# A change to a kernel

A Trainium2 kernel in raw Bass. Each change is traced through the code before it is run; then its result is given, and at the end why.

## The inputs

From the reference program:

~~~python
kernel_name = 'mk_seq_postln_d4_jaxref_r8_9bddb6'
~~~

The reference program's inputs, by name, type and shape:

~~~text
L0_attn_x: float32 [4, 512, 128]
L0_attn_W_attn: float32 [128, 384]
L0_attn_b_attn: float32 [384]
L0_attn_W_proj: float32 [128, 128]
L0_attn_b_proj: float32 [128]
L0_ffn_wqkv: float32 [2, 128, 1536]
L0_ffn_q_scale: float32 [2, 64]
L0_ffn_k_scale: float32 [2, 64]
L0_ffn_wo: float32 [2, 512, 128]
L0_ffn_ln_g: float32 [2, 128]
L0_ffn_ln_b: float32 [2, 128]
L0_ffn_w1: float32 [2, 128, 682]
L0_ffn_b1: float32 [2, 682]
L0_ffn_w2: float32 [2, 341, 128]
L0_ffn_b2: float32 [2, 128]
L1_attn_Wq: float32 [128, 128]
L1_attn_Wk: float32 [128, 128]
L1_attn_Wv: float32 [128, 128]
L1_attn_u: float32 [16, 8]
L1_attn_v: float32 [16, 8]
L1_attn_Wo: float32 [128, 128]
L1_attn_bo: float32 [128]
L1_ffn_Wg: float32 [8, 128]
L1_ffn_W1: float32 [8, 256, 128]
L1_ffn_W2: float32 [8, 256, 128]
L1_ffn_W3: float32 [8, 128, 256]
L2_attn_Wq: float32 [128, 128]
L2_attn_bq: float32 [128]
L2_attn_Wk: float32 [128, 128]
L2_attn_bk: float32 [128]
L2_attn_Wv: float32 [128, 128]
L2_attn_bv: float32 [128]
L2_attn_Wo: float32 [128, 128]
L2_attn_bo: float32 [128]
L2_ffn_w1_w: float32 [512, 128]
L2_ffn_w1_s: float32 [512]
L2_ffn_w2_w: float32 [512, 128]
L2_ffn_w2_s: float32 [512]
L2_ffn_h1_w: float32 [512, 512]
L2_ffn_h1_s: float32 [512]
L2_ffn_h2_w: float32 [512, 512]
L2_ffn_h2_s: float32 [512]
L2_ffn_w3_w: float32 [128, 512]
L2_ffn_w3_s: float32 [128]
L3_attn_Wq: float32 [1024, 128]
L3_attn_Wk: float32 [1024, 128]
L3_attn_Wv: float32 [1024, 128]
L3_attn_Wo: float32 [128, 1024]
L3_attn_bo: float32 [128]
L3_attn_rel_k_table: float32 [33, 64]
L3_attn_rel_v_table: float32 [33, 64]
L3_ffn_w_gate: float32 [16, 128]
L3_ffn_w1_e: float32 [16, 64, 128]
L3_ffn_w3_e: float32 [16, 64, 128]
L3_ffn_w2_e: float32 [16, 128, 64]
L3_ffn_w1_s: float32 [128, 128]
L3_ffn_w3_s: float32 [128, 128]
L3_ffn_w2_s: float32 [128, 128]
~~~

## The kernel

This version passes the check below. Parts that the changes do not touch are left out, as marked.

~~~python
import numpy as np
import concourse.bass as bass
from concourse import mybir
F32 = mybir.dt.float32
BF = mybir.dt.bfloat16
U32 = mybir.dt.uint32
ALU = mybir.AluOpType
ACT = mybir.ActivationFunctionType
AX = mybir.AxisListType.X
NB, NT, T = 4, 4, 512
NEG = -1e30
R8 = 1 / float(np.sqrt(np.float32(8.0)))
# ... lines 13 to 31 left out
    at, out = 0, {}
# ... lines 33 to 50 left out
    ca, sa = np.concatenate([cos, cos], 1), np.concatenate([-sin, sin], 1)
# ... lines 52 to 91 left out
    for n, sp in enumerate(parts(slopes)):
        al[2 * n], al[2 * n + 1] = sp[:, None], sp[:, None]
        ar[2 * n], ar[2 * n + 1] = 256 * (jj // 256), jj % 256
    for n, sp in enumerate(parts(-(slopes[:, None] * jj[None].astype(f)))):
# ... lines 96 to 126 left out
    wq, wk = v["L1_attn_Wq"], v["L1_attn_Wk"]
# ... lines 128 to 176 left out
        src = cb if r == "cb" else o
# ... lines 178 to 185 left out
        self.sem, self.name, self.per = sem, name, per
        self.begin = {k: base + per * i for i, k in enumerate(keys)}
    def at(self, key, part=None):
        if key not in self.begin:
# ... lines 190 to 194 left out
    def wait_ge(self, signal, *key, part=None):
        value = signal.at(key, part) if signal else 0
        if value and self.seen.get(signal.name, 0) < value:
            self.engine.wait_ge(signal.sem, value)
            self.seen[signal.name] = value
class Turns:
    def __init__(self, plan, n, freed_by):
        self.slot, self.before = {}, {}
        held, i = [(None,)] * n, 0
        for step in plan:
            if step[0] in freed_by:
                self.slot[step], self.before[step] = i % n, held[i % n]
                by = freed_by[step[0]]
                held[i % n] = (by, *step[1:]) if isinstance(by, Signal) else by(*step[1:])
                i += 1
    def freed(self, *step):
        return self.before[step]
class Core:
    def __init__(self, nc, A, out):
# ... lines 214 to 216 left out
        sb = lambda n, s, d=F32: self.enter(nc.sbuf_tensor(n, s, d))
# ... lines 218 to 221 left out
        self.XT = sb("XT", [128, NB, 516])
        self.XK = sb("XK", [128, NB, T])
        self.YB = sb("YB", [128, 2, T])
        self.ST = sb("ST", [128, 2, 64])
        self.words = 28100
        self.AR = sb("AR", [128, self.words])
        self.PS = self.enter(nc.psum_tensor("PS", [128, 8, 512], F32))
        self.bank = [self.PS[:, i, :] for i in range(8)]
        self.W = {}
# ... lines 231 to 278 left out
def normalise_vector(e, w, vs, ss, key, y, st, dst):
    for q in range(NT):
        i = e.bn_stats(st[:, 6 * q:6 * q + 6], y[:, 128 * q:128 * q + 128])
    i.then_inc(vs.sem, 1)
    at = vs.per - 5
    w.wait_ge(vs, *key, part=at + 1)
    for q in range(NT):
        i = e.bn_aggr(st[:, 24 + 2 * q:26 + 2 * q], st[:, 6 * q:6 * q + 6])
    i.then_inc(vs.sem, 1)
    w.wait_ge(vs, *key, part=at + 2)
    e.tensor_scalar_add(st[:, 32:36], st[:, 25:32:2], 1e-5).then_inc(vs.sem, 1)
    w.wait_ge(ss, *key)
    e.reciprocal(st[:, 40:44], st[:, 36:40]).then_inc(vs.sem, 1)
    w.wait_ge(vs, *key, part=at + 4)
    for q in range(NT):
        i = e.tensor_scalar(dst[:, 128 * q:128 * q + 128], y[:, 128 * q:128 * q + 128],
                            st[:, 24 + 2 * q:25 + 2 * q], st[:, 40 + q:41 + q], ALU.subtract, ALU.mult)
    i.then_inc(vs.sem, 1)
def normalise_scalar(e, w, vs, ss, key, st):
    w.wait_ge(vs, *key, part=vs.per - 2)
    e.activation(st[:, 36:40], st[:, 32:36], ACT.Sqrt).then_inc(ss.sem, 1)
# ... lines 300 to 305 left out
        self.C = C
        self.plan = [("pad",)] + [("turn", b) for b in range(NB)]
        self.parts = {"t": {"turn": 1}, "v": {"pad": 1, "turn": 1}}
        self.S = C.flags(self.plan, self.parts)
# ... lines 310 to 316 left out
        C, S = self.C, self.S
# ... lines 318 to 326 left out
        C, load = self.C, self.load
# ... lines 328 to 332 left out
class Paired:
    def __init__(self, C, kind):
        self.C, self.kind = C, kind
        nc, W = C.nc, C.W
        C.used = 0
# ... lines 338 to 341 left out
        self.PARTS = [bf(128, 768, 3) for _ in range(2)]
        self.FT, self.RST = [cv(128, 512) for _ in range(2)], [cv(128, 512) for _ in range(2)]
# ... lines 344 to 346 left out
        self.MB, self.MR = [bf(16, 192, 3) for _ in range(2)], cv(16, 128)
        self.OG = [[cv(128, 512) for _ in range(4)] for _ in range(2)]
        self.on, self.OT, self.RD = cv(128, 512), cv(128, 512), cv(128, 4, 16)
# ... lines 350 to 357 left out
        self.plan = self.order()
# ... lines 359 to 366 left out
        S = self.S = C.flags(self.plan, self.parts)
# ... lines 368 to 375 left out
        splits = [s for s in self.plan if s[0] in ("sa", "sb")]
        freed = {k: S[n] for k, n in (("sa", "v_sa"), ("sb", "g_sb"))}
        stored = lambda b, x: (S["y_store", x], b)
        self.ft, self.rst = Turns(splits, 2, freed), Turns(splits, 2, freed)
        self.pt = Turns(splits, 2, {"sa": stored, "sb": stored})
        self.slots = Turns(self.plan, 3, {"scores": S["v_scores"], "turned": S["s_turned"]})
        self.seven = Turns(self.plan, 1, {"lin": S["v_lin"], "rows": S["s_rows"], "value": S["v_value"], "piece": S["v_piece"],
                                          "proj": S["v_proj"], "turnx": S["s_turnx"]})
    def order(self):
        D, N = 12, 80
        plan, post = [("init",)], []
        def split(b, x):
            return [("lin", b, x), ("sb" if b else "sa", b, x)]
        plan += split(0, 1) + split(0, 0) + [("fetch", k) for k in range(4)]
        for t in range(N + D + 3):
            m = t - D
            b, at = t // 20, t % 20
# ... lines 393 to 423 left out
        for step in self.plan:
            if step[0] in self.parts["t"]:
                self.on_tensor(e, w, step)
    def on_tensor(self, e, w, step):
        C, S, W, M0 = self.C, self.S, self.C.W, self.M0
        kind, key = step[0], step[1:]
        b7, b6 = C.bank[7], C.bank[6]
        if kind in self.seven_kinds:
# ... lines 432 to 453 left out
            e.transpose(b7[0:16, 0:128], self.NM[k % 2].rearrange("p r a q -> p (r a q)"), C.ident).then_inc(S["t_rows"].sem, 1)
# ... lines 455 to 471 left out
        elif kind == "group":
# ... lines 473 to 479 left out
            for j in range(4):
                r, p = j // 2, j % 2
                at, a = ((5 * k + p, 0), (5 * k + 2 + p, 128), (5 * k + 4, 256 * p), (5 * k + 2 + p, 0))[kb]
# ... lines 483 to 501 left out
            i.then_inc(S["t_proj"].sem, 1)
# ... lines 503 to 505 left out
            i.then_inc(S["t_proj"].sem, 1)
# ... lines 507 to 510 left out
    seven_kinds = ("lin", "rows", "value", "piece", "proj", "turnx")
    def vector(self, e, w):
        for step in self.plan:
            if step[0] in self.parts["v"]:
                self.on_vector(e, w, step)
    def on_vector(self, e, w, step):
        C, S = self.C, self.S
        kind, key = step[0], step[1:]
        b7 = C.bank[7]
# ... lines 520 to 528 left out
        elif kind == "lin":
            b, x = key
            sp = ("sb" if b else "sa", b, x)
# ... lines 532 to 543 left out
            e.tensor_tensor(r, self.FT[self.ft.slot[step]], p[:, 0, :], ALU.subtract).then_inc(S["v_sa"].sem, 1)
            w.wait_ge(S["s_sa"], *key)
            e.tensor_tensor(p[:, 2, :], r, p[:, 1, :], ALU.subtract).then_inc(S["v_sa"].sem, 1)
        elif kind == "scores":
            k, f = key[0] // 5, key[0] % 5
            s = self.slots.slot[step]
            nm, src = self.NM[k % 2], C.PS[:, 2 * s:2 * s + 2, :]
# ... lines 551 to 560 left out
        elif kind == "value":
            b, = key
            dst, src = self.VP[b % 2].rearrange("p (k h) c -> p k h c", k=4), b7.rearrange("p (k h c) -> p k h c", k=4, h=16)
# ... lines 564 to 568 left out
            i.then_inc(S["v_value"].sem, 1)
        elif kind == "piece":
            b, q = key
            vp, rq = S["v_piece"], self.RD[:, q, :]
            o4 = b7.rearrange("p (h c) -> p h c", h=16)
# ... lines 574 to 584 left out
            e.tensor_tensor(y, y, b7, ALU.add).then_inc(S["v_proj"].sem, 1)
# ... lines 586 to 590 left out
        for step in self.plan:
# ... lines 592 to 594 left out
        C, S = self.C, self.S
        kind, key = step[0], step[1:]
        b7, b6 = C.bank[7], C.bank[6]
# ... lines 598 to 601 left out
            e.activation(p[:, 0, :], self.FT[self.ft.slot[step]], ACT.Copy).then_inc(S["s_sa"].sem, 1)
            w.wait_ge(S["v_sa"], *key, part=1)
            e.activation(p[:, 1, :], r, ACT.Copy).then_inc(S["s_sa"].sem, 1)
# ... lines 605 to 608 left out
            e.activation(self.MF[k % 2], b7[0:16, 0:128], ACT.Copy).then_inc(S["s_rows"].sem, 1)
# ... lines 610 to 626 left out
            e.activation(self.OT, b7, ACT.Copy).then_inc(S["s_proj"].sem, 1)
# ... lines 628 to 632 left out
            e.activation(C.XT[:, b, 0:512], b7, ACT.Copy).then_inc(S["s_turnx"].sem, 1)
    def gpsimd(self, e, w):
        for step in self.plan:
            if step[0] in self.parts["g"]:
                self.on_gpsimd(e, w, step)
    def on_gpsimd(self, e, w, step):
        C, S = self.C, self.S
        kind, key = step[0], step[1:]
# ... lines 641 to 643 left out
            i.then_inc(S["g_init"].sem, 1)
# ... lines 645 to 676 left out
        elif kind == "proj":
            b, = key
            w.wait_ge(S["v_fin"], b - 2)
            e.tensor_tensor(C.YB[:, b % 2, :].rearrange("p (q c) -> p q c", q=4), C.XK[:, b, :].rearrange("p (q c) -> p q c", q=4),
                            self.bo.unsqueeze(1).broadcast_to((128, 4, 128)), ALU.add).then_inc(S["g_proj"].sem, 1)
    def sync(self, e, w, weights):
        C, S = self.C, self.S
        for step in self.plan:
            kind, key = step[0], step[1:]
            if kind == "init" and self.kind == 2:
                w.wait_ge(S["g_init"])
                for _, KS in self.CK:
                    for r in range(2):
                        e.dma_start(KS[64 * r + 48:64 * r + 57], C.A["ar"].unsqueeze(1).broadcast_to((9, 2, 512))).then_inc(S["y_ar"].sem, 16)
            elif kind == "weights":
                weights(e, w)
            elif kind in ("sa", "sb"):
                b, x = key
                p, st = self.PARTS[self.pt.slot[step]], S["y_store", x]
# ... lines 696 to 698 left out
                w.wait_ge(S["v_sa" if kind == "sa" else "g_sb"], *key)
                if x:
                    e.dma_start(z[:, 0:3, :], p[:, 0:3, :]).then_inc(st.sem, 16)
                    e.dma_start(z[:, 3:5, :], p[:, 0:2, :]).then_inc(st.sem, 16)
                    e.dma_start(z[:, 5:6, :], p[:, 0:1, :]).then_inc(st.sem, 16)
                else:
                    for n, a, c in ((0, 0, 3), (1, 3, 2), (2, 5, 1)):
                        e.dma_start(z[:, a:a + c, :], p[:, n:n + 1, :].broadcast_to((128, c, 512))).then_inc(st.sem, 16)
            elif kind == "fetch":
# ... lines 708 to 710 left out
                w.wait_ge(S["g_init"])
                w.wait_ge(S["y_ar"])
                w.wait_ge(S["t_turned"], 5 * (k - 5) + 4)
                for x in (1, 0):
                    z = self.SP[b % 2][x].rearrange("(r i) -> r i", r=48)
                    w.wait_ge(S["y_store", x], b)
# ... lines 717 to 733 left out
class Shifted:
    FIRST = (((0, 3, 0),), ((0, 2, 0), (0, 0, 384)), ((0, 1, 0), (1, 2, 256)), ((1, 0, 0),), ((1, 1, 0), (1, 3, 384)))
    SECOND = (((0, 0, 0),), ((0, 1, 0), (1, 0, 384)), ((0, 2, 0), (1, 1, 256)), ((1, 3, 0),), ((1, 2, 0), (0, 3, 384)))
    def __init__(self, C):
        self.C = C
        W = C.W
        C.used = 0
# ... lines 741 to 750 left out
        self.PARTS = [cv(128, 768).bitcast(BF).rearrange("p (a i) -> p a i", a=3) for _ in range(2)]
        self.FT, self.RST, self.LO = [cv(128, 512) for _ in range(2)], [cv(128, 512) for _ in range(2)], cv(128, 512)
        self.vp = cv(128, 64, 32)
        self.PT = [cv(128, 2, 512) for _ in range(6)]
        self.MB = [cv(48, 64).bitcast(BF) for _ in range(2)]
        self.MP, self.MR = [cv(128, 24).bitcast(BF).rearrange("p (a r) -> p a r", a=3) for _ in range(2)], cv(128, 16)
        self.OG = [cv(128, 512) for _ in range(4)]
        self.on, self.OT = cv(128, 512), cv(128, 512)
        self.NMS, self.NMX = [cv(128, 4, 8) for _ in range(2)], [cv(128, 16, 4) for _ in range(2)]
        self.RD, self.QKV = cv(128, 4, 16), cv(128, 4, 128)
        self.TMP = cv(128, 512)
        self.SUP, self.VS = [cv(128, 4, 16) for _ in range(2)], [cv(128, 4, 128) for _ in range(2)]
        self.LASTROW = cv(128, 16)
        self.SP = [[[C.dram(f"SP{i}{gi}{x}", (6 * 128 * 512,), BF) for x in range(3)] for gi in range(2)] for i in range(2)]
        self.ZM = [C.dram(f"ZM{i}", (3 * 16 * 128,), BF) for i in range(2)]
# ... lines 766 to 776 stand in the diff
        for x in range(3):
            for gi in range(2):
                S["y_store", gi, x] = C.flag(f"y_store{3 * gi + x}", [(b,) for b in range(NB)], 48)
        for r in range(4):
            S["y_fetch", r] = C.flag(f"y_fetch{r}", [(k,) for k in range(r, 16, 4)], 48)
        for r in range(2):
# ... lines 783 to 811 stand in the diff
            if 0 <= m < N and m % 40 == 3:
                plan.append(("value", m // 40))
            if 0 <= m < N:
# ... lines 815 to 824 stand in the diff
                if g == 4:
# ... lines 826 to 847 stand in the diff
                self.on_tensor(e, w, step)
    def on_tensor(self, e, w, step):
# ... lines 850 to 879 stand in the diff
                for up, q, a in self.FIRST[f]:
                    lo, hi = (128 * q, 512) if up else (0, 128 * q + 128)
                    e.matmul(o[:, a:a + hi - lo], QS[0:96, up, j, 128 * q:128 * q + 128], KS[0:96, j, lo:hi], start=True, stop=False)
                    if up:
                        m = 128 if q == 3 else 256
                        i = e.matmul(o[:, a:a + m], W["idb"], self.upcor[:, 0:m], start=False, stop=True)
# ... lines 886 to 897 stand in the diff
            s = self.slots.slot[step]
            w.wait_ge(S["y_rows", k % 2], k)
            w.wait_ge(*self.slots.freed(*step))
            for r in range(2):
                j = 2 * pr + r
                for up, kb, a in self.SECOND[g]:
                    lo, hi = (0, 128 * kb + 128) if up else (128 * kb, 512)
# ... lines 905 to 907 left out
        elif kind == "group":
            k, g = key
            b = k // 4
            if g == 0:
                w.wait_ge(S["s_take"], k - 1)
                w.wait_ge(S["v_value"], b)
# ... lines 914 to 920 left out
        elif kind == "value":
            b, = key
            for k in range(4):
                i = e.matmul(b7[:, 128 * k:128 * k + 128], C.XT[:, b, 128 * k:128 * k + 128], self.wv, start=True, stop=True)
            i.then_inc(S["t_value"].sem, 1)
        elif kind == "piece":
            b, q = key
            w.wait_ge(S["s_take"], 4 * b + 3)
# ... lines 929 to 941 stand in the diff
        elif kind == "turnx":
            b, = key
            w.wait_ge(S["v_fin"], b)
            turn_tensor(e, C, b, b7).then_inc(S["t_turnx"].sem, 1)
    @property
    def upcor(self):
        at = offsets("cb")[0]
        return self.C.CB[:, at["up"][0]:at["cor"][1]]
    def vector(self, e, w):
        for step in self.plan:
            if step[0] in self.parts["v"]:
                self.on_vector(e, w, step)
    def on_vector(self, e, w, step):
        C, S, W = self.C, self.S, self.C.W
        kind, key = step[0], step[1:]
        b7 = C.bank[7]
        if kind == "init":
# ... lines 959 to 962 left out
            for _, KS in self.CK:
# ... lines 964 to 1004 stand in the diff
            k, f, pr = key[0] // 10, key[0] // 2 % 5, key[0] % 2
            s = self.slots.slot[step]
            nm, src = self.NMS[k % 2][:, 2 * pr:2 * pr + 2, :], C.PS[:, 2 * s:2 * s + 2, :]
            w.wait_ge(S["v_rows"], k - 2, part=1)
            w.wait_ge(S["t_scores"], *key)
            if f == 2:
                i = e.tensor_reduce(nm[:, :, 1:7:5], src.rearrange("p r (x j) -> p r x j", x=2), AX, ALU.max, negate=True)
            else:
                for up, q, a in self.FIRST[f]:
                    wd = 512 - 128 * q if up else 128 * q + 128
                    i = e.tensor_reduce(nm[:, :, 4 * up + q:4 * up + q + 1], src[:, :, a:a + wd], AX, ALU.max, negate=True)
            i.then_inc(S["v_scores"].sem, 1)
        elif kind == "rows":
            k, = key
            b, c = k // 4, k % 4
            vr, nm = S["v_rows"], self.NMS[k % 2]
# ... lines 1021 to 1027 stand in the diff
            e.scalar_tensor_tensor(o, sup, -1.0, o, ALU.mult, ALU.min).then_inc(vr.sem, 1)
        elif kind == "value":
# ... lines 1030 to 1033 left out
            e.tensor_copy(self.vp.rearrange("p (k h) c -> p k h c", k=4)[:, :, :, 0:8],
                          b7.rearrange("p (k h c) -> p k h c", k=4, h=16)).then_inc(S["v_value"].sem, 1)
        elif kind == "first":
            b, = key
            sup = self.SUP[b % 2]
            w.wait_ge(S["v_rows"], 4 * b + 3)
            e.tensor_tensor(sup, sup, self.NMX[b % 2].rearrange("p h q -> p q h"), ALU.add).then_inc(S["v_first"].sem, 1)
        elif kind == "piece":
            self.piece_vector(e, w, *key)
        elif kind == "proj":
            b, = key
            y = C.YB[:, b % 2, :]
# ... lines 1046 to 1055 stand in the diff
            w.wait_ge(S["v_lk"], b, gi)
        elif x == 1:
# ... lines 1058 to 1087 stand in the diff
        o4 = b7.rearrange("p (h c) -> p h c", h=16)
        src, dn = o4[:, :, 0:8], o4[:, :, 8]
        dst = self.on[:, 128 * q:128 * q + 128].rearrange("p (h c) -> p h c", h=16)
        rq = self.RD[:, q, :]
        w.wait_ge(S["t_piece"], b, q)
# ... lines 1093 to 1106 stand in the diff
            if step[0] in self.parts["s"]:
                self.on_scalar(e, w, step)
    def on_scalar(self, e, w, step):
        C, S = self.C, self.S
# ... lines 1111 to 1128 stand in the diff
            w.wait_ge(S["t_group"], (m - 6) // 10, (m - 6) // 2 % 5)
            w.wait_ge(S["t_turned"], m)
            e.activation(self.PT[m % 6], C.PS[:, 2 * s:2 * s + 2, :], ACT.Exp).then_inc(S["s_turned"].sem, 1)
        elif kind == "take":
# ... lines 1133 to 1135 left out
            e.activation(self.OG[k % 4], b6, ACT.Copy).then_inc(S["s_take"].sem, 1)
        elif kind == "first":
# ... lines 1138 to 1150 stand in the diff
            e.activation(C.XT[:, b, 0:512], b7, ACT.Copy).then_inc(S["s_turnx"].sem, 1)
    def gpsimd(self, e, w):
        for step in self.plan:
            if step[0] in self.parts["g"]:
                self.on_gpsimd(e, w, step)
    def on_gpsimd(self, e, w, step):
        C, S = self.C, self.S
        kind, key = step[0], step[1:]
        if kind == "init":
            e.memset(self.LASTROW, 0.0).then_inc(S["g_init"].sem, 1)
            w.wait_ge(S["g_init"], part=1)
            e.affine_select(out=self.LASTROW, in_=self.LASTROW, compare_op=ALU.not_equal, fill=NEG,
# ... lines 1163 to 1179 stand in the diff
            e.tensor_copy(p[:, 1, :], r).then_inc(gs.sem, 1)
            w.wait_ge(gs, *key, part=3)
            e.tensor_tensor(p[:, 2, :], r, p[:, 1, :], ALU.subtract).then_inc(gs.sem, 1)
        elif kind == "rows":
            k, = key
            b, c = k // 4, k % 4
# ... lines 1186 to 1192 stand in the diff
            w.wait_ge(gr, k, part=2)
            e.tensor_copy(mp[:, 1, :], self.MR).then_inc(gr.sem, 1)
            w.wait_ge(gr, k, part=3)
            e.tensor_tensor(mp[:, 2, :], self.MR, mp[:, 1, :], ALU.subtract).then_inc(gr.sem, 1)
        elif kind == "turned":
# ... lines 1198 to 1209 left out
        elif kind == "proj":
            b, = key
            w.wait_ge(S["v_fin"], b - 2)
            e.tensor_tensor(C.YB[:, b % 2, :].rearrange("p (q c) -> p q c", q=4), C.XK[:, b, :].rearrange("p (q c) -> p q c", q=4),
                            self.bo.unsqueeze(1).broadcast_to((128, 4, 128)), ALU.add).then_inc(S["g_proj"].sem, 1)
    def sync(self, e, w, weights):
        S = self.S
        for step in self.plan:
# ... lines 1218 to 1231 stand in the diff
                    e.dma_start(z[:, 5:6, :], p[:, 0:1, :]).then_inc(st.sem, 16)
                else:
                    for n, a, c in ((0, 0, 3), (1, 3, 2), (2, 5, 1)):
                        e.dma_start(z[:, a:a + c, :], p[:, n:n + 1, :].broadcast_to((128, c, 512))).then_inc(st.sem, 16)
            elif kind == "fetch":
                k, = key
                b, gi, c0 = k // 4, k // 2 % 2, k % 2
                QS, KS = self.CK[k % 4]
                w.wait_ge(S["t_turned"], 10 * (k - 4) + 9)
                for x in range(3):
                    src = self.SP[b % 2][gi][x].rearrange("(r i) -> r i", r=96)[:, 2048 * c0:2048 * c0 + 2048]
# ... lines 1243 to 1253 stand in the diff
                    e.dma_start(QS[96:99, x, :, :].rearrange("p h i -> p (h i)"), z.rearrange("(a i) -> a i", a=3)).then_inc(S["y_rows", k % 2].sem, 16)
class Local:
    def __init__(self, C):
        self.C = C
        C.used = 0
# ... lines 1259 to 1269 left out
        self.O, self.OT = [rc(4160 + 512 * i, 512) for i in range(2)], [rc(5184, 512), cv(128, 512)]
        self.plan = self.order()
# ... lines 1272 to 1280 left out
        S = self.S = C.flags(self.plan, self.parts)
# ... lines 1282 to 1287 left out
    def order(self):
        N, plan, work = 32, [("init",), ("tabs",)], []
# ... lines 1290 to 1303 left out
        for n in range(N + 2):
# ... lines 1305 to 1334 left out
            if n >= 2 and n % 4 == 1:
                L, at = n // 4 - 1, 2 * n
# ... lines 1337 to 1349 left out
        for at, L, steps in work:
# ... lines 1351 to 1359 left out
        for step in self.plan:
            if step[0] in self.parts["t"]:
                self.on_tensor(e, w, step)
    def on_tensor(self, e, w, step):
        C, S, W = self.C, self.S, self.C.W
        kind, key = step[0], step[1:]
# ... lines 1366 to 1368 left out
        if step in self.ring.slot:
            o = C.bank[2 + self.ring.slot[step]]
            w.wait_ge(*self.ring.freed(*step))
        if kind in ("proj", "v"):
# ... lines 1373 to 1375 left out
                     start=True, stop=True).then_inc(S["t_" + kind].sem, 1)
        elif kind in ("turnq", "turnk"):
# ... lines 1378 to 1381 left out
            i.then_inc(S["t_" + kind].sem, 1)
# ... lines 1383 to 1402 left out
            i.then_inc(S["t_flip"].sem, 1)
        elif kind == "av":
            PT = self.PT[n % 2]
# ... lines 1406 to 1419 left out
            i.then_inc(S["t_ot"].sem, 1)
# ... lines 1421 to 1426 left out
        elif kind in ("mid", "five"):
            L = n
# ... lines 1429 to 1434 left out
            i.then_inc(S["t_" + kind].sem, 1)
        elif kind in ("one", "two"):
            L = n
            w.wait_ge(S["s_mid" if kind == "one" else "v_ln"], L)
            for q in range(NT):
                src = self.HT[:, L % NB, 64 + 128 * q:192 + 128 * q] if kind == "one" else self.GLS[:, 0, 128 * q:128 * q + 128]
                i = e.transpose(o[:, 128 * q:128 * q + 128], src, C.ident)
            i.then_inc(S["t_" + kind].sem, 1)
        elif kind in ("hg", "ha"):
# ... lines 1444 to 1447 left out
        elif kind == "four":
            L = n
# ... lines 1450 to 1459 left out
        for step in self.plan:
            if step[0] in self.parts["v"]:
                self.on_vector(e, w, step)
    def on_vector(self, e, w, step):
        C, S, W, X1 = self.C, self.S, self.C.W, self.X1
# ... lines 1465 to 1494 left out
        elif kind == "norm":
            L = n
# ... lines 1497 to 1535 left out
        elif kind == "two":
            L = n
# ... lines 1538 to 1547 left out
        elif kind == "four":
            L = n
# ... lines 1550 to 1632 left out
    def on_gpsimd(self, e, w, step):
# ... lines 1634 to 1638 left out
        elif kind == "tabs":
            for l in (0, 1):
                for i, (a, x) in enumerate((("rqa", "qs"), ("rqb", "qss"), ("rka", "ks"), ("rkb", "kss"))):
                    last = e.tensor_tensor(self.TB[l][i], W[a].rearrange("p (t d) -> p t d", t=4),
# ... lines 1643 to 1657 left out
    def sync(self, e, w, weights):
        S = self.S
        for step in self.plan:
            if step[0] == "even":
# ... lines 1662 to 1665 left out
                src = self.VO[(n - 1) % 4] if n % 4 else self.VO[n % 4]
# ... lines 1667 to 1682 left out
class Experts:
# ... lines 1684 to 1701 left out
    def order(self):
        gate = lambda b: [("gate1", b), ("gate2", b), ("gate3", b)]
        plan, todo = gate(0), []
        for n in range(self.N + 2):
            if n < self.N:
                plan.append(("hidden", n))
                if n % 16 == 3 and n // 16 + 1 < NB:
                    todo = gate(n // 16 + 1)
# ... lines 1710 to 1754 left out
    def vector(self, e, w):
        C, S, W = self.C, self.S, self.C.W
        for step in self.plan:
# ... lines 1758 to 1796 left out
            elif kind == "outward":
# ... lines 1798 to 1800 left out
                src = y if ex else C.XK[:, b, :]
# ... lines 1802 to 2665 left out
~~~

## The check

Each version is built for the chip and then run in the instruction-level simulator with its race detector on. The run must end, and the outputs must be finite and agree with the reference within bounds. A version can fail by a data race, a semaphore race, a deadlock, NaN or inf, wrong values, a read of memory that it has not written, or a refusal by the build. The simulator fills memory that was never written with NaN and refuses most reads of bytes that still belong to an earlier tile. The race detector takes semaphore waits and drains, with what follows from them, as order. Queue order serves between TensorE's matmuls and transposes, except in the row-tile case below; on another engine it does not order a compute instruction's write after an earlier compute instruction's read, whatever the distance. It also counts as data races, when nothing orders them, two engines on one PSUM bank and 32-partition quadrant, reads included; two matmuls from different row tiles of one tiling mode into one bank and quadrant; and two Pool instructions in which different Q7 cores both read or both write the same 16 partitions, the cores being counted from each operand's start partition. A wait on an engine's compute instruction covers its earlier compute instructions. Most reads of SBUF or PSUM bytes last written under another tensor's name are refused, padding included.

## Change 1, to the kernel above

~~~diff
--- before.py
+++ after.py
@@ -766,11 +766,11 @@
         self.wv, self.wo, self.bo = W["Wv1"], W["Wo1"], W["bo1"]
         self.plan = self.order()
         self.parts = {
-            "t": {"lk": 1, "ls": 1, "lw": 1, "beside": 3, "scores": 1, "rows": 1, "turned": 1, "group": 1, "value": 1, "piece": 1,
-                  "proj": 2, "turnx": 1},
-            "v": {"init": 3, "lk": 1, "ls": 1, "lw": 1, "lu": 1, "sa": 2, "beside": 7, "scores": 1, "rows": 2, "value": 1, "first": 1,
-                  "piece": 4, "proj": 1, "fin": 5},
-            "s": {"sa": 2, "rows": 1, "turned": 1, "take": 1, "first": 1, "proj": 1, "fin": 1, "turnx": 1},
+            "t": {"lk": 1, "ls": 1, "lw": 1, "beside": 1, "scores": 1, "flip": 1, "turned": 1, "group": 1, "value": 1, "piece": 1,
+                  "ot": 1, "proj": 1, "turnx": 1},
+            "v": {"init": 3, "lk": 1, "ls": 1, "lw": 1, "lu": 1, "sa": 1, "beside": 4, "scores": 1, "rows": 2, "value": 1, "first": 1,
+                  "piece": 4, "proj": 1, "ln": 3, "fin": 2},
+            "s": {"sa": 1, "flip": 1, "turned": 1, "take": 1, "first": 1, "ot": 1, "ln": 1, "turnx": 1},
             "g": {"init": 2, "lw": 1, "sb": 4, "rows": 4, "turned": 1, "proj": 1},
         }
         S = self.S = C.flags(self.plan, self.parts)
@@ -783,29 +783,27 @@
             S["y_rows", r] = C.flag(f"y_back{r}", [(k,) for k in range(r, 16, 2)], 32)
         S["y_out"] = C.flag("y_out", [(k,) for k in range(16)], 16)
         stored = lambda b, gi, x: (S["y_store", gi, x], b)
-        splits = [s for s in self.plan if s[0] in ("sa", "sb")]
-        freed = {k: S[n] for k, n in (("sa", "v_sa"), ("sb", "g_sb"))}
-        self.ft = Turns([s for s in splits if s[3] != 1], 2, freed)
-        self.rst = Turns(splits, 2, freed)
-        self.pt = Turns(splits, 2, {"sa": stored, "sb": stored})
+        splits = [("split", *s[1:4]) for s in self.plan if s[0] == "sb" or s[0] == "sa" and s[4] == 0]
+        self.ft = Turns([s for s in splits if s[3] != 1], 2, {"split": self.done})
+        self.rst = Turns(splits, 2, {"split": self.done})
+        self.pt = Turns(splits, 2, {"split": stored})
         self.slots = Turns(self.plan, 3, {"scores": S["v_scores"], "turned": S["s_turned"]})
-        self.seven = Turns(self.plan, 1, {"lk": S["v_lk"], "ls": S["v_ls"], "lw": S["v_lw"], "beside": S["v_beside"], "rows": S["s_rows"],
-                                          "value": S["v_value"], "piece": S["v_piece"], "proj": S["v_proj"], "turnx": S["s_turnx"]})
+        ahead = {"lk": S["v_lk"], "ls": S["v_ls"], "lw": S["v_lw"]}
+        first = [s for s in self.plan if s[0] in ahead and s[1:3] == (0, 0)]
+        self.early = Turns(first, 6, ahead)
+        self.seven = Turns([s for s in self.plan if s not in first], 1, {
+            **ahead, "beside": S["v_beside"], "flip": S["s_flip"], "value": S["v_value"], "piece": S["v_piece"], "ot": S["s_ot"],
+            "proj": S["v_proj"], "turnx": S["s_turnx"]})
     def order(self):
-        D, N = 18, 160
-        plan, post, todo = [("init",)], [], []
-        def ahead(b):
-            out, sp = [], "sb" if b else "sa"
-            for gi in range(2):
-                out += [[("lk", b, gi), (sp, b, gi, 0)], [("ls", b, gi, 0)], [("lw", b, gi, 0), (sp, b, gi, 1)],
-                        [("ls", b, gi, 1)], [("lw", b, gi, 1), ("lu", b, gi), (sp, b, gi, 2)]]
-            return out
-        begin = ahead(0)
-        for i, x in enumerate(begin):
-            plan += x
-            if i % 5 == 4:
-                plan += [("fetch", 2 * (i // 5)), ("fetch", 2 * (i // 5) + 1)]
-        plan.append(("beside", 0))
+        D, N = 20, 160
+        post, todo = [], []
+        sa = lambda x, p: ("sa", 0, 0, x, p)
+        plan = [("init",), ("lk", 0, 0), ("ls", 0, 0, 0), sa(0, 0), ("lw", 0, 0, 0), sa(0, 1), ("ls", 0, 0, 1), sa(1, 0),
+                ("lw", 0, 0, 1), sa(1, 1), ("lu", 0, 0), sa(2, 0), sa(2, 1), ("fetch", 0), ("fetch", 1)]
+        def ahead(b, gi):
+            return [[("lk", b, gi), ("sb", b, gi, 0)], [("ls", b, gi, 0)], [("lw", b, gi, 0), ("sb", b, gi, 1)],
+                    [("ls", b, gi, 1)], [("lw", b, gi, 1)], [("lu", b, gi), ("sb", b, gi, 2)]]
+        beside = lambda b: [[("beside", b, x)] for x in range(3)]
         for t in range(N + D + 5):
             m = t - D
             b, at = t // 40, t % 40
@@ -815,10 +813,14 @@
                 plan.append(("turned", m))
             if t < N:
                 plan.append(("scores", t))
-            if t == 8:
+            if t == 20:
                 plan.append(("weights",))
-            if at == 0:
-                todo = ahead(b + 1) if b + 1 < NB else []
+            if t == 0:
+                todo = ahead(0, 1) + [[("fetch", 2), ("fetch", 3)]] + beside(0)
+            if at == 2 and b + 1 < NB:
+                todo += ahead(b + 1, 0) + ahead(b + 1, 1)
+            if at == 32 and b + 1 < NB:
+                todo += beside(b + 1)
             if m >= 4 and m % 2 == 0 and m < N + 4:
                 k, g = (m - 4) // 10, (m - 4) // 2 % 5
                 plan.append(("group", k, g))
@@ -826,22 +828,23 @@
                     plan.append(("take", k))
                     if k % 4 == 3:
                         post += [[("first", k // 4)]] + [[("piece", k // 4, q)] for q in range(NT)]
-                        post += [[(s, k // 4)] for s in ("proj", "fin", "turnx")]
+                        post += [[(s, k // 4)] for s in ("ot", "proj", "ln", "fin", "turnx")]
             if 10 <= t < N + 10 and t % 10 == 2:
                 plan.append(("rows", t // 10 - 1))
-            if t % 2 == 1:
-                if todo:
+            if 10 <= t < N + 10 and t % 10 == 6:
+                plan.append(("flip", t // 10 - 1))
+            elif t % 10 in (0, 1, 3, 5, 7, 8, 9) or t < 11:
+                if post:
+                    plan += post.pop(0)
+                elif todo:
                     plan += todo.pop(0)
-                elif post:
-                    plan += post.pop(0)
-                if at == 39 and b + 1 < NB:
-                    plan.append(("beside", b + 1))
             if 0 <= m < N and m % 10 == 9 and m // 10 + 4 < 16:
                 plan.append(("fetch", m // 10 + 4))
         for x in post:
             plan += x
         return plan
-    seven_kinds = ("lk", "ls", "lw", "beside", "rows", "value", "piece", "proj", "turnx")
+    def linear(self, *step):
+        return self.C.bank[self.early.slot[step] if step in self.early.slot else 7]
     def tensor(self, e, w):
         for step in self.plan:
             if step[0] in self.parts["t"]:
@@ -850,30 +853,30 @@
         C, S, W = self.C, self.S, self.C.W
         kind, key = step[0], step[1:]
         b7, b6 = C.bank[7], C.bank[6]
-        if kind in self.seven_kinds:
+        if step in self.seven.before:
             w.wait_ge(*self.seven.freed(*step))
         if kind == "lk":
             b, gi = key
-            e.matmul(b7, W["WkX"][:, 128 * gi:128 * gi + 128], C.XT[:, b, 0:512], start=True, stop=True).then_inc(S["t_lk"].sem, 1)
+            e.matmul(self.linear(*step), W["WkX"][:, 128 * gi:128 * gi + 128], C.XT[:, b, 0:512], start=True,
+                     stop=True).then_inc(S["t_lk"].sem, 1)
         elif kind in ("ls", "lw"):
             b, gi, up = key
             wq = W["WqX" if kind == "ls" else "WqS"][:, 128 * gi:128 * gi + 128]
-            e.matmul(b7, wq, C.XT[:, b, up:512 + up], start=True, stop=True).then_inc(S["t_" + kind].sem, 1)
+            e.matmul(self.linear(*step), wq, C.XT[:, b, up:512 + up], start=True, stop=True).then_inc(S["t_" + kind].sem, 1)
         elif kind == "beside":
-            b, = key
+            b, part = key
             qn = W["WqX"].rearrange("p (g c) -> p g c", g=2)[:, :, 0:64]
             kn = W["WkX"].rearrange("p (g c) -> p g c", g=2)[:, :, 0:64]
-            for part, (o, x) in enumerate(((0, qn), (1, kn), (1, self.wv))):
-                if part:
-                    w.wait_ge(S["v_beside"], b, part=(1, 2)[part - 1])
-                for k in range(4):
-                    i = e.matmul(b7[:, 128 * k:128 * k + 128], C.XT[:, b, 128 * k + o:128 * k + 128 + o], x, start=True, stop=True)
-                i.then_inc(S["t_beside"].sem, 1)
+            o, x = ((0, qn), (1, kn), (1, self.wv))[part]
+            for k in range(4):
+                i = e.matmul(b7[:, 128 * k:128 * k + 128], C.XT[:, b, 128 * k + o:128 * k + 128 + o], x, start=True, stop=True)
+            i.then_inc(S["t_beside"].sem, 1)
         elif kind == "scores":
             k, f, pr = key[0] // 10, key[0] // 2 % 5, key[0] % 2
             QS, KS = self.CK[k % 4]
             s = self.slots.slot[step]
             w.wait_ge(S["y_fetch", k % 4], k)
+            w.wait_ge(S["v_lw"], 0, 0, 1)
             w.wait_ge(*self.slots.freed(*step))
             for r in range(2):
                 o, j = C.bank[2 * s + r], 2 * pr + r
@@ -886,12 +889,11 @@
                     else:
                         i = e.matmul(o[:, a + hi - 128:a + hi], W["idb"], W["cau"], start=False, stop=True)
             i.then_inc(S["t_scores"].sem, 1)
-        elif kind == "rows":
+        elif kind == "flip":
             k, = key
-            b, c = k // 4, k % 4
             w.wait_ge(S["g_rows"], k)
             e.matmul(b7[0:48, 0:128], self.MP[k % 2].rearrange("p a r -> p (a r)"), W["idb"], start=True,
-                     stop=True).then_inc(S["t_rows"].sem, 1)
+                     stop=True).then_inc(S["t_flip"].sem, 1)
         elif kind == "turned":
             k, g, pr = key[0] // 10, key[0] // 2 % 5, key[0] % 2
             QS, KS = self.CK[k % 4]
@@ -929,13 +931,15 @@
             for c in range(4):
                 i = e.transpose(b7[:, 128 * c:128 * c + 128], self.OG[c][:, 128 * q:128 * q + 128], C.ident)
             i.then_inc(S["t_piece"].sem, 1)
-        elif kind == "proj":
+        elif kind == "ot":
             b, = key
             w.wait_ge(S["v_piece"], b, 3)
             for q in range(NT):
                 i = e.transpose(b7[:, 128 * q:128 * q + 128], self.on[:, 128 * q:128 * q + 128], C.ident)
-            i.then_inc(S["t_proj"].sem, 1)
-            w.wait_ge(S["s_proj"], b)
+            i.then_inc(S["t_ot"].sem, 1)
+        elif kind == "proj":
+            b, = key
+            w.wait_ge(S["s_ot"], b)
             for q in range(NT):
                 i = e.matmul(b7[:, 128 * q:128 * q + 128], self.OT[:, 128 * q:128 * q + 128], self.wo, start=True, stop=True)
             i.then_inc(S["t_proj"].sem, 1)
@@ -964,41 +968,41 @@
                 i = e.memset(KS[96:99, :, :], 1.0)
             i.then_inc(vi.sem, 1)
         elif kind == "lk":
-            b, gi = key
-            sp = ("sb" if b else "sa", b, gi, 0)
+            sp = ("split", *key, 0)
             w.wait_ge(*self.ft.freed(*sp))
-            w.wait_ge(S["t_lk"], b, gi)
-            e.tensor_tensor(self.FT[self.ft.slot[sp]], b7, W["Tk"], ALU.add).then_inc(S["v_lk"].sem, 1)
+            w.wait_ge(S["t_lk"], *key)
+            e.tensor_tensor(self.FT[self.ft.slot[sp]], self.linear(*step), W["Tk"], ALU.add).then_inc(S["v_lk"].sem, 1)
         elif kind == "ls":
             b, gi, up = key
-            sp = ("sb" if b else "sa", b, gi, 2)
+            sp = ("split", b, gi, 2)
             f = self.FT[self.ft.slot[sp]] if up else self.LO
             if up:
                 w.wait_ge(*self.ft.freed(*sp))
-            elif gi or b:
-                pb, pg = (b, gi - 1) if gi else (b - 1, 1)
-                w.wait_ge(S["g_sb" if pb else "v_sa"], pb, pg, 1)
+            elif b + gi:
+                pb, pg = (b, 0) if gi else (b - 1, 1)
+                w.wait_ge(*self.done(pb, pg, 1))
                 w.wait_ge(S["v_lu"], pb, pg)
             w.wait_ge(S["t_ls"], *key)
-            e.scalar_tensor_tensor(f, b7, W["uvX"][:, gi:gi + 1], W["Cu" if up else "Cl"], ALU.add, ALU.mult).then_inc(S["v_ls"].sem, 1)
+            e.scalar_tensor_tensor(f, self.linear(*step), W["uvX"][:, gi:gi + 1], W["Cu" if up else "Cl"], ALU.add,
+                                   ALU.mult).then_inc(S["v_ls"].sem, 1)
         elif kind == "lw":
             b, gi, up = key
             w.wait_ge(S["g_lw"], *((b, gi, 0) if up else (b, 0, 1) if gi else (b - 1, 1, 1)))
             w.wait_ge(S["t_lw"], *key)
-            e.scalar_tensor_tensor(self.TMP, b7, W["uvS"][:, gi:gi + 1], W["Su" if up else "Sl"], ALU.add, ALU.mult).then_inc(S["v_lw"].sem, 1)
+            e.scalar_tensor_tensor(self.TMP, self.linear(*step), W["uvS"][:, gi:gi + 1], W["Su" if up else "Sl"], ALU.add,
+                                   ALU.mult).then_inc(S["v_lw"].sem, 1)
         elif kind == "lu":
-            b, gi = key
-            f = self.FT[self.ft.slot["sb" if b else "sa", b, gi, 2]]
-            w.wait_ge(S["g_lw"], b, gi, 1)
+            f = self.FT[self.ft.slot[("split", *key, 2)]]
+            w.wait_ge(S["g_lw"], *key, 1)
             e.scalar_tensor_tensor(f, self.LO, W["acm"], f, ALU.mult, ALU.add).then_inc(S["v_lu"].sem, 1)
         elif kind == "sa":
-            p, r = self.PARTS[self.pt.slot[step]], self.RST[self.rst.slot[step]]
-            src = self.LO if step[3] == 1 else self.FT[self.ft.slot[step]]
-            w.wait_ge(S["s_sa"], *key, part=1)
-            w.wait_ge(*self.rst.freed(*step))
-            e.tensor_tensor(r, src, p[:, 0, :], ALU.subtract).then_inc(S["v_sa"].sem, 1)
+            src, p, r = self.buffers(*key[0:3])
             w.wait_ge(S["s_sa"], *key)
-            e.tensor_tensor(p[:, 2, :], r, p[:, 1, :], ALU.subtract).then_inc(S["v_sa"].sem, 1)
+            if key[3]:
+                e.tensor_tensor(p[:, 2, :], r, p[:, 1, :], ALU.subtract).then_inc(S["v_sa"].sem, 1)
+            else:
+                w.wait_ge(*self.rst.freed("split", *key[0:3]))
+                e.tensor_tensor(r, src, p[:, 0, :], ALU.subtract).then_inc(S["v_sa"].sem, 1)
         elif kind == "beside":
             self.beside_vector(e, w, *key)
         elif kind == "scores":
@@ -1021,7 +1025,7 @@
             o = self.NMX[b % 2][:, 4 * c:4 * c + 4, :]
             sup = self.SUP[b % 2][:, :, 4 * c:4 * c + 4].rearrange("p q h -> p h q")
             w.wait_ge(S["v_scores"], 10 * k + 9)
-            w.wait_ge(S["v_beside"], b)
+            w.wait_ge(S["v_beside"], b, 1)
             w.wait_ge(S["v_first"], b - 2)
             e.tensor_tensor(o, nm[:, :, 0:4], nm[:, :, 4:8], ALU.min).then_inc(vr.sem, 1)
             w.wait_ge(vr, k, part=1)
@@ -1046,10 +1050,29 @@
             w.wait_ge(S["g_proj"], b)
             w.wait_ge(S["t_proj"], b)
             e.tensor_tensor(y, y, b7, ALU.add).then_inc(S["v_proj"].sem, 1)
+        elif kind == "ln":
+            b, = key
+            vl, y, st = S["v_ln"], C.YB[:, b % 2, :], C.ST[:, b % 2, :]
+            w.wait_ge(S["v_proj"], b)
+            for q in range(NT):
+                i = e.bn_stats(st[:, 6 * q:6 * q + 6], y[:, 128 * q:128 * q + 128])
+            i.then_inc(vl.sem, 1)
+            w.wait_ge(vl, b, part=1)
+            for q in range(NT):
+                i = e.bn_aggr(st[:, 24 + 2 * q:26 + 2 * q], st[:, 6 * q:6 * q + 6])
+            i.then_inc(vl.sem, 1)
+            w.wait_ge(vl, b, part=2)
+            e.tensor_scalar_add(st[:, 32:36], st[:, 25:32:2], 1e-5).then_inc(vl.sem, 1)
         elif kind == "fin":
             b, = key
-            w.wait_ge(S["v_proj"], b)
-            normalise_vector(e, w, S["v_fin"], S["s_fin"], key, C.YB[:, b % 2, :], C.ST[:, b % 2, :], C.XK[:, b, :])
+            y, st, dst = C.YB[:, b % 2, :], C.ST[:, b % 2, :], C.XK[:, b, :]
+            w.wait_ge(S["s_ln"], b)
+            e.reciprocal(st[:, 40:44], st[:, 36:40]).then_inc(S["v_fin"].sem, 1)
+            w.wait_ge(S["v_fin"], b, part=1)
+            for q in range(NT):
+                i = e.tensor_scalar(dst[:, 128 * q:128 * q + 128], y[:, 128 * q:128 * q + 128],
+                                    st[:, 24 + 2 * q:25 + 2 * q], st[:, 40 + q:41 + q], ALU.subtract, ALU.mult)
+            i.then_inc(S["v_fin"].sem, 1)
     def formed(self, w, b, gi, x):
         S = self.S
         if x == 0:
@@ -1058,30 +1081,36 @@
             w.wait_ge(S["g_lw"], b, gi, 0)
         else:
             w.wait_ge(S["v_lu"], b, gi)
-    def beside_vector(self, e, w, b):
+    def done(self, b, gi, x):
+        return (self.S["g_sb"], b, gi, x) if b + gi else (self.S["v_sa"], 0, 0, x, 1)
+    def buffers(self, *split):
+        s = ("split", *split)
+        src = self.LO if split[2] == 1 else self.FT[self.ft.slot[s]]
+        return src, self.PARTS[self.pt.slot[s]], self.RST[self.rst.slot[s]]
+    def beside_vector(self, e, w, b, part):
         C, S, W = self.C, self.S, self.C.W
-        b7, vb, QKV = C.bank[7], self.S["v_beside"], self.QKV
-        sup = self.SUP[b % 2]
-        w.wait_ge(S["t_beside"], b, part=1)
-        for k in range(4):
-            i = e.tensor_tensor(QKV[:, k, 0:128], b7[:, 128 * k:128 * k + 128], W["ub"], ALU.add)
-        i.then_inc(vb.sem, 1)
-        w.wait_ge(S["t_beside"], b, part=2)
-        w.wait_ge(vb, b, part=1)
-        e.tensor_tensor(QKV[:, :, 0:128], QKV[:, :, 0:128], b7.rearrange("p (k c) -> p k c", k=4), ALU.mult).then_inc(vb.sem, 1)
-        w.wait_ge(vb, b, part=2)
-        w.wait_ge(S["v_piece"], b - 2, 3)
-        for k in range(4):
-            i = e.tensor_reduce(sup[:, k, :].rearrange("p (g h) -> p g h", g=2),
-                                QKV[:, k, :].rearrange("p (g c h) -> p g h c", g=2, c=8), AX, ALU.add)
-        i.then_inc(vb.sem, 1)
-        w.wait_ge(vb, b, part=3)
-        e.tensor_scalar(sup, sup, R8, None, ALU.mult).then_inc(vb.sem, 1)
-        w.wait_ge(vb, b, part=4)
-        w.wait_ge(S["g_init"], part=2)
-        e.tensor_tensor(sup[:, 3, :], sup[:, 3, :], self.LASTROW, ALU.add).then_inc(vb.sem, 1)
-        w.wait_ge(S["t_beside"], b, part=3)
-        e.tensor_copy(self.VS[b % 2], b7.rearrange("p (k c) -> p k c", k=4)).then_inc(vb.sem, 2)
+        vb, QKV, sup = self.S["v_beside"], self.QKV, self.SUP[b % 2]
+        o4 = C.bank[7].rearrange("p (k c) -> p k c", k=4)
+        w.wait_ge(S["t_beside"], b, part)
+        if part == 0:
+            e.tensor_tensor(QKV, o4, W["ub"].unsqueeze(1).broadcast_to((128, 4, 128)), ALU.add).then_inc(vb.sem, 4)
+        elif part == 1:
+            w.wait_ge(vb, b, 0)
+            e.tensor_tensor(QKV, QKV, o4, ALU.mult).then_inc(vb.sem, 1)
+            w.wait_ge(vb, b, 1, part=1)
+            w.wait_ge(S["v_piece"], b - 2, 3)
+            for k in range(4):
+                i = e.tensor_reduce(sup[:, k, :].rearrange("p (g h) -> p g h", g=2),
+                                    QKV[:, k, :].rearrange("p (g c h) -> p g h c", g=2, c=8), AX, ALU.add)
+            i.then_inc(vb.sem, 1)
+            w.wait_ge(vb, b, 1, part=2)
+            e.tensor_scalar(sup, sup, R8, None, ALU.mult).then_inc(vb.sem, 1)
+            w.wait_ge(vb, b, 1, part=3)
+            w.wait_ge(S["g_init"], part=2)
+            e.tensor_tensor(sup[:, 3, :], sup[:, 3, :], self.LASTROW, ALU.add).then_inc(vb.sem, 1)
+        else:
+            w.wait_ge(S["v_piece"], b - 2, 3)
+            e.tensor_copy(self.VS[b % 2], o4).then_inc(vb.sem, 4)
     def piece_vector(self, e, w, b, q):
         C, S = self.C, self.S
         b7, vp = C.bank[7], S["v_piece"]
@@ -1093,14 +1122,14 @@
         sup = self.SUP[b % 2]
         vs = self.VS[b % 2][:, q, :].rearrange("p (h c) -> p h c", h=16)
         w.wait_ge(S["s_first"], b)
-        w.wait_ge(S["v_beside"], b)
+        w.wait_ge(S["v_beside"], b, 2)
         e.tensor_tensor(rq, dn, sup[:, q, :], ALU.add)
         e.tensor_tensor(vs, vs, sup[:, q, :].unsqueeze(2).broadcast_to((128, 16, 8)), ALU.mult).then_inc(vp.sem, 1)
         w.wait_ge(vp, b, q, part=1)
         e.tensor_tensor(vs, src, vs, ALU.add).then_inc(vp.sem, 1)
         e.reciprocal(rq, rq).then_inc(vp.sem, 1)
         w.wait_ge(vp, b, q, part=3)
-        w.wait_ge(S["t_proj"], b - 1, part=1)
+        w.wait_ge(S["t_ot"], b - 1)
         e.tensor_tensor(dst, vs, rq.unsqueeze(2).broadcast_to((128, 16, 8)), ALU.mult).then_inc(vp.sem, 1)
     def scalar(self, e, w):
         for step in self.plan:
@@ -1111,18 +1140,19 @@
         kind, key = step[0], step[1:]
         b7, b6 = C.bank[7], C.bank[6]
         if kind == "sa":
-            p, r = self.PARTS[self.pt.slot[step]], self.RST[self.rst.slot[step]]
-            src = self.LO if step[3] == 1 else self.FT[self.ft.slot[step]]
-            self.formed(w, *key)
-            w.wait_ge(*self.pt.freed(*step))
-            e.activation(p[:, 0, :], src, ACT.Copy).then_inc(S["s_sa"].sem, 1)
-            w.wait_ge(S["v_sa"], *key, part=1)
-            e.activation(p[:, 1, :], r, ACT.Copy).then_inc(S["s_sa"].sem, 1)
-        elif kind == "rows":
+            src, p, r = self.buffers(*key[0:3])
+            if key[3]:
+                w.wait_ge(S["v_sa"], *key[0:3], 0)
+                e.activation(p[:, 1, :], r, ACT.Copy).then_inc(S["s_sa"].sem, 1)
+            else:
+                self.formed(w, *key[0:3])
+                w.wait_ge(*self.pt.freed("split", *key[0:3]))
+                e.activation(p[:, 0, :], src, ACT.Copy).then_inc(S["s_sa"].sem, 1)
+        elif kind == "flip":
             k, = key
             w.wait_ge(S["y_out"], k - 2)
-            w.wait_ge(S["t_rows"], k)
-            e.activation(self.MB[k % 2], b7[0:48, 0:128], ACT.Copy).then_inc(S["s_rows"].sem, 1)
+            w.wait_ge(S["t_flip"], k)
+            e.activation(self.MB[k % 2], b7[0:48, 0:128], ACT.Copy).then_inc(S["s_flip"].sem, 1)
         elif kind == "turned":
             m, = key
             s = self.slots.slot[step]
@@ -1138,13 +1168,16 @@
             b, = key
             w.wait_ge(S["v_first"], b)
             e.activation(self.SUP[b % 2], self.SUP[b % 2], ACT.Exp).then_inc(S["s_first"].sem, 1)
-        elif kind == "proj":
+        elif kind == "ot":
             b, = key
             w.wait_ge(S["t_proj"], b - 1)
-            w.wait_ge(S["t_proj"], b, part=1)
-            e.activation(self.OT, b7, ACT.Copy).then_inc(S["s_proj"].sem, 1)
-        elif kind == "fin":
-            normalise_scalar(e, w, S["v_fin"], S["s_fin"], key, C.ST[:, key[0] % 2, :])
+            w.wait_ge(S["t_ot"], b)
+            e.activation(self.OT, b7, ACT.Copy).then_inc(S["s_ot"].sem, 1)
+        elif kind == "ln":
+            b, = key
+            st = C.ST[:, b % 2, :]
+            w.wait_ge(S["v_ln"], b)
+            e.activation(st[:, 36:40], st[:, 32:36], ACT.Sqrt).then_inc(S["s_ln"].sem, 1)
         elif kind == "turnx":
             b, = key
             w.wait_ge(S["t_turnx"], b)
@@ -1163,17 +1196,16 @@
                             base=-127, pattern=[[0, 16]], channel_multiplier=1).then_inc(S["g_init"].sem, 1)
         elif kind == "lw":
             b, gi, up = key
-            f = self.FT[self.ft.slot["sb" if b else "sa", b, gi, 2]] if up else self.LO
+            f = self.FT[self.ft.slot["split", b, gi, 2]] if up else self.LO
             w.wait_ge(S["v_lw"], *key)
             e.tensor_tensor(f, f, self.TMP, ALU.add).then_inc(S["g_lw"].sem, 1)
         elif kind == "sb":
             gs = S["g_sb"]
-            src = self.LO if step[3] == 1 else self.FT[self.ft.slot[step]]
-            p, r = self.PARTS[self.pt.slot[step]], self.RST[self.rst.slot[step]]
+            src, p, r = self.buffers(*key)
             self.formed(w, *key)
-            w.wait_ge(*self.pt.freed(*step))
+            w.wait_ge(*self.pt.freed("split", *key))
             e.tensor_copy(p[:, 0, :], src).then_inc(gs.sem, 1)
-            w.wait_ge(*self.rst.freed(*step))
+            w.wait_ge(*self.rst.freed("split", *key))
             w.wait_ge(gs, *key, part=1)
             e.tensor_tensor(r, src, p[:, 0, :], ALU.subtract).then_inc(gs.sem, 1)
             w.wait_ge(gs, *key, part=2)
@@ -1186,7 +1218,7 @@
             gr, mp = S["g_rows"], self.MP[k % 2]
             f = self.NMX[b % 2][:, 4 * c:4 * c + 4, :].rearrange("p h q -> p (h q)")
             w.wait_ge(S["v_rows"], k)
-            w.wait_ge(S["t_rows"], k - 2)
+            w.wait_ge(S["t_flip"], k - 2)
             e.tensor_copy(mp[:, 0, :], f).then_inc(gr.sem, 1)
             w.wait_ge(gr, k, part=1)
             e.tensor_tensor(self.MR, f, mp[:, 0, :], ALU.subtract).then_inc(gr.sem, 1)
@@ -1218,14 +1250,14 @@
             kind, key = step[0], step[1:]
             if kind == "weights":
                 weights(e, w)
-            elif kind in ("sa", "sb"):
-                b, gi, x = key
-                p, st = self.PARTS[self.pt.slot[step]], S["y_store", gi, x]
+            elif kind == "sb" or kind == "sa" and key[3]:
+                b, gi, x = key[0:3]
+                p, st = self.buffers(b, gi, x)[1], S["y_store", gi, x]
                 z = self.SP[b % 2][gi][x].rearrange("(a p i) -> p a i", a=6, p=128)
                 for c in range(2):
                     k = 4 * (b - 2) + 2 * gi + c
                     w.wait_ge(S["y_fetch", k % 4], k)
-                w.wait_ge(S["v_sa" if kind == "sa" else "g_sb"], *key)
+                w.wait_ge(*self.done(b, gi, x))
                 if x:
                     e.dma_start(z[:, 0:3, :], p[:, 0:3, :]).then_inc(st.sem, 16)
                     e.dma_start(z[:, 3:5, :], p[:, 0:2, :]).then_inc(st.sem, 16)
@@ -1243,11 +1275,11 @@
                     dst = QS[0:96, x - 1, :, :] if x else KS[0:96]
                     w.wait_ge(S["y_store", gi, x], b)
                     e.dma_start(dst.rearrange("p h i -> p (h i)"), src).then_inc(S["y_fetch", k % 4].sem, 16)
-            elif kind == "rows":
+            elif kind == "flip":
                 k, = key
                 QS, z, mb = self.CK[k % 4][0], self.ZM[k % 2], self.MB[k % 2]
                 w.wait_ge(S["y_rows", k % 2], k - 2)
-                w.wait_ge(S["s_rows"], k)
+                w.wait_ge(S["s_flip"], k)
                 e.dma_start(z.rearrange("(p i) -> p i", p=48), mb).then_inc(S["y_out"].sem, 16)
                 w.wait_ge(S["y_out"], k)
                 for x in range(2):
~~~

### Trace

1. Hunks, in order.
 - parts: `beside` becomes 1/4 per key; `rows` on TensorE/ScalarE becomes `flip`; `sa` becomes 1 per half; `ot` and `ln` are new; `fin` is 2.
 - Turns: splits renamed `split`, `ft` and `rst` freed by `done`; new `early` ring of 6; `seven` omits the early steps.
 - order: D 18 to 20, new prologue, todo/post cadence.
 - tensor: `linear(*step)` banks, `beside` per part, `scores` waits `v_lw(0,0,1)`, `ot` split from `proj`.
 - vector: `sa` in halves, `ln`/`fin` split, `beside_vector` by part, `piece` waits.
 - scalar, gpsimd, sync: the same renames.

2. Early banks. `first` holds lk(0,0), ls(0,0,0), lw(0,0,0), ls(0,0,1), lw(0,0,1): five steps, slots 0 to 4, hence banks 0 to 4. `linear(self, *step)` rebuilds the same tuple, so TensorE writer and VectorE reader pick the same bank. Could scores overwrite a bank still being read? Scores slot 0 is banks 0-1, slot 1 is 2-3, slot 2 is 4-5, and their `before` is `(None,)` at first. The added `w.wait_ge(S["v_lw"], 0, 0, 1)` is on the last early VectorE read, which covers the four earlier ones. Each early bank is written once, so no wait is needed between early writes. That closes it. Bank 7 starts with lk(0,1), with nothing before it in this plan.

3. Prologue split. sa(0,0): ScalarE writes p0 and increments s_sa; VectorE waits `s_sa(0,0,0,0)` and writes r. sa(0,1): ScalarE waits `v_sa(0,0,0,0)` and writes p1; VectorE waits `s_sa(0,0,0,1)` and writes p2. Does VectorE's read of its own r lack a wait? s_sa for half 1 follows ScalarE's wait on v_sa for half 0, so r has landed. One increment per key matches parts 1. Sync acts only when `key[3]` is 1, waiting `done` = v_sa(0,0,x,1), which follows both p1 and p2.

4. Slots of the split. Order is (0,0,0),(0,0,1),(0,0,2),(0,1,0)...: PARTS and RST slots 0,1,0,1. sa(2,0) on ScalarE waits y_store(0,0) of b=0, issued by sync right after sa(0,1); VectorE waits v_sa(0,0,0,1) for RST 0. FT: (0,0,0) is slot 0, (0,0,2) slot 1, (0,1,0) slot 0 again after v_sa(0,0,0,1). `done` gives g_sb when `b + gi` is nonzero, and sb keys are exactly those. LO for (0,1) waits `done(0,0,1)` and v_lu(0,0), so both the split readers and lu are finished. Every key that `done` gives exists.

5. lw and lu. The first lw(0,0,0) writes TMP; Pool adds to LO. lw(0,0,1) waits g_lw(0,0,0) before rewriting TMP. lu waits g_lw(0,0,1), then reads LO and FT; sa(2,0) goes through `formed` to v_lu. VectorE at sa(1,0) waits on ScalarE, which waits g_lw(0,0,0), which waits an lw already earlier on VectorE. All waits point backward in the plan, so no cycle here.

6. Cadence by hand. At t=0 todo holds 6 + 1 + 3 = 10 items; `t < 11` pops one each at t=0..9, so fetch 2 and 3 come at t=6, beside(0) at 7,8,9. rows 0 is at t=12, flip 0 at 16, turned 0 at 20. At t=2 twelve items for b=1 are appended; pops at 10,11,13,15,17,18 finish group 0, and 19,20,21,23,25,27 finish group 1. fetch 4 is at t=29, fetch 6 at t=49: both after their stores. beside(1) is queued at 32 and popped at 33,35,37, before rows 4 at 52.
 Middle: t=42 queues b=2, popped 43 to 59. Take 3 at t=62 queues ten post items, popped 63 to 77; beside(2), queued at 72, goes at 78,79,80, before rows 8 at 92. fetch 8 is at 69.
 Last: rows 15 at 162, flip 15 at 166, turned 150 at 170, take 15 at 182; one post item at 183 and the rest appended after the loop. No step is lost or doubled.

7. beside counts. Part 0 increments 4; part 1 does 1+1+1+1; part 2 increments 4: the new parts 4 each. Could part 0 of b+1 overwrite QKV under the reduce of b? VectorE itself waited `vb(b,1,part=2)`, the reduce's increment. SUP is ready at v_beside(b,1), on which rows waits; VS at (b,2), on which piece waits. VS and SUP rewrites wait v_piece(b-2,3). Bank 7 between parts: `seven` gives v_beside(b,0), then (b,1), then (b,2), with keys of two fields on both sides.
 Operands: QKV is [128,4,128]; `W["ub"]` was added to 128 columns and is now broadcast over 4, the form `bo` already takes. Only o4 is in PSUM, so there is one PSUM input, as the Trainium skill's PSUM page demands for VectorE.

8. flip. Pool waits t_flip(k-2) before rewriting MP; TensorE waits g_rows(k); ScalarE copies b7 after t_flip(k), MB guarded by y_out(k-2); sync waits s_flip(k). MR, single-buffered, is rewritten after Pool's own wait on g_rows(k) part 1, which covers the previous read. fetch(k) at t=10k-11 precedes flip(k) at 10k+16, so the QS rows 96:99 are free through t_turned.

9. ot, proj, ln, fin. TensorE `ot` waits v_piece(b,3); ScalarE writes OT after t_proj(b-1) and t_ot(b); `proj` waits s_ot(b), also bank 7's release. `on` is rewritten by piece after t_ot(b-1). ln: bn_stats after v_proj(b), then vl parts 1 and 2, three increments; ScalarE waits v_ln and takes the square root; fin waits s_ln, reciprocal, part 1, normalise: 2 increments. Does ln(b) overwrite ST[b%2] under fin(b-2)? v_proj(b) follows g_proj(b), which waits v_fin(b-2). Closed. XK is rewritten after g_proj(b) has read it.

10. Remaining names. `seven_kinds`, t_rows, s_rows, s_proj, s_fin have no printed use left in this class. Two entries are added net in `parts` (t: ot; v: ln). The flag allocator and the `weights` routine, now at t=20, are left out; their effect is not judged. No buffer grows.

11. Weighing. No fault was found. The riskiest new access is the early use of banks 0 to 4, shared with scores, closed by the `v_lw(0,0,1)` wait. Remaining doubt lies in omitted lines. The forecast is a pass.

Verdict before the run: it passes the check (chance of passing: 85 in 100).

### Result

The version passed the check.

## Why change 1 passed

A near version deadlocked:

~~~text
DeadlockException: Deadlock detected!
simulate(): machine quiescent with 54 timeline(s) still parked — deadlock:
  core 0 I-15344: parked on SemWait { wait: SyncWait { sync_type: semaphore, id: 126, ant_name: Some("v_piece"), wait_mode: sem_ge_imm, wait_value: Some(48), wait_reg: None }, receive_overhead_ns: 7 }
  core 0 I-20407: parked on SemWait { wait: SyncWait { sync_type: semaphore, id: 115, ant_name: Some("t_turned"), wait_mode: sem_ge_imm, wait_value: Some(124), wait_reg: None }, receive_overhead_ns: 8 }
[cut]
~~~

From that version to this one:

~~~diff
--- before.py
+++ after.py
@@ -819,5 +819,7 @@
                 todo = ahead(0, 1) + [[("fetch", 2), ("fetch", 3)]] + beside(0)
             if at == 2 and b + 1 < NB:
-                todo += ahead(b + 1, 0) + ahead(b + 1, 1) + beside(b + 1)
+                todo += ahead(b + 1, 0) + ahead(b + 1, 1)
+            if at == 32 and b + 1 < NB:
+                todo += beside(b + 1)
             if m >= 4 and m % 2 == 0 and m < N + 4:
                 k, g = (m - 4) // 10, (m - 4) // 2 % 5
~~~

The place most easily broken was queue position. `beside_vector` part 1 makes VectorE run `w.wait_ge(S["v_piece"], b - 2, 3)`, and VectorE itself does the pieces. So `beside(b,1)` must follow `piece(b-2,3)` in the plan.

In the passing version, `if at == 32` queues `beside(2)` at t=72. Post items, queued at t=62, are popped first: `piece(0,3)` goes at 69, `beside(2,1)` at 79. For b=3 the pair is 109 and 119.

The near version queued `beside(2)` at t=42, behind twelve `ahead` items ending at 59. Its parts 0 and 1 were popped at 60 and 61, before post existed. VectorE then waits for pieces that stand later in its own stream. TensorE stops at `value(1)`, t=63, whose bank 7 turn waits for `beside(2,1)`; `turned(43)`, next, never issues.

The message names no steps. Likely `v_piece` 48 is `piece(0,3)`, 16 over a base of 32, and `t_turned` 124 is `turned(43)`, 44 over 80. Those bases come from left-out lines; with base 0, 48 would be `piece(2,3)`, which no `beside` awaits.

The deciding rule is the code's: an engine's stream, emitted in plan order, cannot pass its own unmet wait.

On a chip. No chip run of this version is shown, and a pass in the simulator leaves that open.

The trace in hindsight. The forecast was right. Step 6 decided it: the pops "63 to 77" and "78,79,80" recount correctly and put every piece of b=0 before `beside(2)`. Step 7 cited the `v_piece(b-2,3)` wait but did not set it against that order, and step 5's "no cycle here" covers the prologue alone. Step 11 named the early banks as riskiest, not this wait. Step 7's bank 7 chain is wrong for b=1: `flip(2)`, t=36, stands between `beside(1,1)`, t=35, and `beside(1,2)`, t=37, so the latter's turn waits for `s_flip(2)` and not `v_beside(1,1)`; the bank stays guarded, since `flip(2)` itself waits for `v_beside(1,1)`.

Step 8: "fetch(k) at t=10k-11" holds from k=4; fetch 0 and 1 are in the prologue, 2 and 3 at t=6, still ahead of their flips. Step 10 left the flag allocator and `weights` unjudged because their lines are left out; the pass settles both for the simulator.

To carry over. When steps are moved between work queues of one static plan, compare each moved step's waits with its pop time, above all a wait on an increment that the same engine makes later.
